# Start-up reordering: four separate first x tiles, value/output weight turning moved into slot 2, new staging PSUM banks, first two score units drained before the main loop

A Trainium2 kernel in raw Bass, reviewed for correctness before it was run.

## The reference

~~~python
import numpy as np
import jax
import jax.numpy as jnp
def _softmax(x, axis=-1):
    return jax.nn.softmax(x, axis=axis)
def _gelu(x):
    return jax.nn.gelu(x, approximate=True)
def _silu(x):
    return jax.nn.silu(x)
def _sigmoid(x):
    return jax.nn.sigmoid(x)
def _layernorm(x, axis=-1, eps=1e-05):
    m = jnp.mean(x, axis=axis, keepdims=True)
    v = jnp.var(x, axis=axis, keepdims=True)
    return (x - m) / jnp.sqrt(v + eps)
def _scatter_add(tgt, idx, src, axis=0):
    return tgt.at[idx].add(src)
def _segment_sum(src, seg, n):
    return jax.ops.segment_sum(src, seg, n)
kernel_name = 'mk_sandwich_d1_jaxref_r4_ea11cb'
def setup_inputs(seed: int=0):
    np.random.seed(seed)
    _w = jnp.asarray
    def _L0_attn_setup():
        import jax, jax.numpy as jnp
        import numpy as np
        D = 256
        K_LOW1 = D // 4
        K_LOW2 = D // 4
        def mix_precision_matmul(x, w):
            d = x.shape[-1]
            w1 = w[:K_LOW1]
            wh = w[K_LOW1:d - K_LOW2]
            w2 = w[d - K_LOW2:]
            y1 = jnp.matmul(x[..., :K_LOW1].astype(jnp.float16), w1.astype(jnp.float16)).astype(jnp.float32)
            yh = jnp.matmul(x[..., K_LOW1:d - K_LOW2], wh)
            y2 = jnp.matmul(x[..., d - K_LOW2:].astype(jnp.float16), w2.astype(jnp.float16)).astype(jnp.float32)
            return y1 + yh + y2
        key = jax.random.key(seed)
        k1, k2, k3, k4 = jax.random.split(key, 4)
        B, N, d = (8, 512, D)
        x = jax.random.normal(k1, (B, N, d), dtype=jnp.float32)
        weight_qkv = jax.random.normal(k2, (d, 3 * d), dtype=jnp.float32) * d ** (-0.5)
        out_w = jax.random.normal(k3, (d, d), dtype=jnp.float32) * d ** (-0.5)
        out_b = jax.random.normal(k4, (d,), dtype=jnp.float32) * 0.01
        return {'x': x, 'weight_qkv': weight_qkv, 'out_w': out_w, 'out_b': out_b}
    _L0_attn_in = _L0_attn_setup()
    def _L0_ffn_setup():
        import jax, jax.numpy as jnp
        import numpy as np
        DIM = 256
        def _reference_tuple_inner(x, W_r, W_k, W_v, mu_r, mu_k):
            B, T, C = x.shape
            x_prev = jnp.concatenate([jnp.zeros((B, 1, C), x.dtype), x[:, :-1, :]], axis=1)
            xr = mu_r * x + (1.0 - mu_r) * x_prev
            xk = mu_k * x + (1.0 - mu_k) * x_prev
            r = jax.nn.sigmoid(jnp.einsum('btc,dc->btd', xr, W_r))
            k = jnp.einsum('btc,dc->btd', xk, W_k)
            k_act = jnp.square(jax.nn.relu(k))
            out = r * jnp.einsum('btc,dc->btd', k_act, W_v)
            new_state = x[:, -1, :]
            return (out, new_state)
        key = jax.random.key(seed)
        ks = jax.random.split(key, 6)
        B, T, C = (8, 512, DIM)
        x = jax.random.normal(ks[0], (B, T, C), dtype=jnp.float32)
        s = 1.0 / np.sqrt(C)
        W_r = jax.random.uniform(ks[1], (C, C), jnp.float32, -s, s)
        W_k = jax.random.uniform(ks[2], (C, C), jnp.float32, -s, s)
        W_v = jax.random.uniform(ks[3], (C, C), jnp.float32, -s, s)
        mu_r = jax.random.uniform(ks[4], (C,), jnp.float32)
        mu_k = jax.random.uniform(ks[5], (C,), jnp.float32)
        return {'x': x, 'W_r': W_r, 'W_k': W_k, 'W_v': W_v, 'mu_r': mu_r, 'mu_k': mu_k}
    _L0_ffn_in = _L0_ffn_setup()
    _d = {'L0_attn_x': _L0_attn_in['x'], 'L0_attn_weight_qkv': _L0_attn_in['weight_qkv'], 'L0_attn_out_w': _L0_attn_in['out_w'], 'L0_attn_out_b': _L0_attn_in['out_b'], 'L0_ffn_W_r': _L0_ffn_in['W_r'], 'L0_ffn_W_k': _L0_ffn_in['W_k'], 'L0_ffn_W_v': _L0_ffn_in['W_v'], 'L0_ffn_mu_r': _L0_ffn_in['mu_r'], 'L0_ffn_mu_k': _L0_ffn_in['mu_k']}
    _x0 = _d['L0_attn_x']
    _d['L0_attn_x'] = jax.random.normal(jax.random.fold_in(jax.random.key(seed), 1), (4, 2048, 256), dtype=_x0.dtype)
    del _x0
    return _d
def reference(L0_attn_x, L0_attn_weight_qkv, L0_attn_out_w, L0_attn_out_b, L0_ffn_W_r, L0_ffn_W_k, L0_ffn_W_v, L0_ffn_mu_r, L0_ffn_mu_k):
    def _L0_attn_ref(x, weight_qkv, out_w, out_b):
        import jax, jax.numpy as jnp
        import numpy as np
        D = 256
        K_LOW1 = D // 4
        K_LOW2 = D // 4
        def mix_precision_matmul(x, w):
            d = x.shape[-1]
            w1 = w[:K_LOW1]
            wh = w[K_LOW1:d - K_LOW2]
            w2 = w[d - K_LOW2:]
            y1 = jnp.matmul(x[..., :K_LOW1].astype(jnp.float16), w1.astype(jnp.float16)).astype(jnp.float32)
            yh = jnp.matmul(x[..., K_LOW1:d - K_LOW2], wh)
            y2 = jnp.matmul(x[..., d - K_LOW2:].astype(jnp.float16), w2.astype(jnp.float16)).astype(jnp.float32)
            return y1 + yh + y2
        d = x.shape[-1]
        qkv = mix_precision_matmul(x, weight_qkv)
        q, k, v = jnp.split(qkv, 3, axis=-1)
        q = q / jnp.sqrt(jnp.asarray(d, dtype=q.dtype))
        qk = jnp.einsum('bqd,bkd->bqk', q, k)
        s = jax.nn.softmax(qk, axis=-1)
        y = jnp.einsum('bqk,bkd->bqd', s, v)
        return jnp.matmul(y, out_w.T) + out_b
    def _L0_ffn_ref(x, W_r, W_k, W_v, mu_r, mu_k):
        import jax, jax.numpy as jnp
        import numpy as np
        DIM = 256
        def _reference_tuple_inner(x, W_r, W_k, W_v, mu_r, mu_k):
            B, T, C = x.shape
            x_prev = jnp.concatenate([jnp.zeros((B, 1, C), x.dtype), x[:, :-1, :]], axis=1)
            xr = mu_r * x + (1.0 - mu_r) * x_prev
            xk = mu_k * x + (1.0 - mu_k) * x_prev
            r = jax.nn.sigmoid(jnp.einsum('btc,dc->btd', xr, W_r))
            k = jnp.einsum('btc,dc->btd', xk, W_k)
            k_act = jnp.square(jax.nn.relu(k))
            out = r * jnp.einsum('btc,dc->btd', k_act, W_v)
            new_state = x[:, -1, :]
            return (out, new_state)
        return _reference_tuple_inner(x, W_r, W_k, W_v, mu_r, mu_k)[0]
    x = L0_attn_x
    x = x + _layernorm(_L0_attn_ref(_layernorm(x, axis=-1), L0_attn_weight_qkv, L0_attn_out_w, L0_attn_out_b), axis=-1)
    x = x + _layernorm(_L0_ffn_ref(_layernorm(x, axis=-1), L0_ffn_W_r, L0_ffn_W_k, L0_ffn_W_v, L0_ffn_mu_r, L0_ffn_mu_k), axis=-1)
    return x
_drawn_inputs = setup_inputs
def setup_inputs(seed=0):
    import zlib
    import numpy as np
    out = dict(_drawn_inputs(seed))
    spreads = {}
    factors = {}
    for name, (base, spread) in spreads.items():
        noise = np.random.default_rng([zlib.crc32(name.encode()), seed]).standard_normal(out[name].shape)
        drawn = base * np.exp(spread * noise) if base else spread * noise
        out[name] = jnp.asarray(drawn.astype(out[name].dtype))
    for name, factor in factors.items():
        out[name] = (out[name] * factor).astype(out[name].dtype)
    return out
~~~

## The kernel before

This version passed the check below.

Parts that the change does not touch are left out, as marked.

~~~python
from contextlib import ExitStack
import concourse.bass as bass
from concourse import mybir
F32 = mybir.dt.float32
F32R = mybir.dt.float32r
F16 = mybir.dt.float16
ALU = mybir.AluOpType
ACT = mybir.ActivationFunctionType
AX = mybir.AxisListType
P = 128
BLK = 512
EPS = 1e-5
LN2 = 0.6931471805599453
def sandwich(nc, x, w_qkv, out_w, out_b, w_r, w_k, w_v, mu_r, mu_k, out):
    NB, N, D = x.shape
    LOW = D // 4
    HALVES = D // P
    NJ = N // BLK
    NT = BLK // P
    NC = N // BLK
    NKT = N // P
    RT = 2
    ROWS = RT * P
    UNITS = RT * NC
    PER = N // ROWS
    H = NB * PER
    STEPS = NKT // UNITS
    RING = 3
    assert D == 2 * P and N % BLK == 0 and NJ == 4 and NT == 4 and UNITS == 8 and PER == 2 * NJ
    X_EXP = 11
    A_EXP = 15
    Q_EXP = X_EXP + A_EXP - 11
    P_EXP = 15
    W_EXP = 15
    MIX_EXP = 11
    LEAST = 2.0 ** -20
    SCALE = float(D) ** -0.5
    EXP = (4, 8)
    HIGH = (6, 9)
    LOWER = (7, 10)
    FIRST_EXP = (7, 8)
    FIRST_HIGH = (7, 9)
    FIRST_LOWER = (7, 10)
    TURN_P = (7, 11)
    INVERT = 10
    VALUES = 15
    LOAD_RES = 17
    Y_HIGH = 23
    Y_LOW = 23
    PROJECT = 25
    ATTEND = 25
    ATT_RSQRT = 26
    ATT_NORM = 26
    RESIDUAL = 27
    RES_STATS = 28
    RES_RSQRT = 31
    MIX_IN = 31
    TURN = 33
    XT = 33
    DIFF = 33
    MIX = (36, 37)
    SPLIT = 39
    SPLIT_LOW = 39
    RECEPT = 42
    KEYS = 42
    RECEPT_OUT = 45
    SQUARE = 44
    SQUARE_LOW = 44
    FEED = 47
    GATE = 47
    GATE_STATS = 48
    GATE_RSQRT = 48
    GATE_NORM = 49
    FINISH = 50
    STORE = 55
    QUERY = -6
    Q_HIGH = -6
    Q_LOW = -3
    PREP, PREP_EVERY = 10, 12
    PREP_LOAD, PREP_STATS, PREP_RSQRT, PREP_NORM, PREP_HIGH, PREP_LOWER, PREP_TURN = -8, 0, 1, 2, 4, 6, 7
    SLOTS = UNITS * (H - 1) + STORE + 1
    DRAIN = H - 1
# ... lines 83 to 86 left out
    with ctx:
        def sb(name, shape, dt=F32):
            return ctx.enter_context(nc.sbuf_tensor(name, shape, dt))
        def sem(name):
            return ctx.enter_context(nc.semaphore(name))
        def bank(name):
            return ctx.enter_context(nc.psum_tensor(name, [P, BLK], F32))
        ident = sb("ident", [P, P])
        twos = sb("twos", [P, P])
        OUT, KEY, REC, VAL = range(4)
# ... lines 97 to 106 left out
        PEAKS = 7
# ... lines 108 to 181 left out
        S = [bank(f"S{i}") for i in range(RING)]
        Y = [bank(f"Y{i}") for i in range(2)]
        M = [bank(f"M{i}") for i in range(3)]
        QUERY_BANK = TURN_BANK = M[0]
        REC_BANK = FEED_BANK = M[1]
        KEY_BANK = OUT_BANK = M[2]
        def f32(ap):
            return ap.bitcast(F32)
        def pair(ap):
            return ap.rearrange("p (t d) -> p t d", t=2)
        def folded(tile):
            return tile[:, :, :] if tile is relu else pair(tile[:, :])
        def unit(h, u):
            return (u % RT, u // RT) if h == 0 else divmod(u, NC)
        def at(k, offset):
            h, rest = divmod(k - offset, UNITS)
            return h if rest == 0 and 0 <= h < H else None
        def begun(k, offset):
            return min(max((k - offset) // UNITS + 1, 0), H)
        def exp_at(k, first, later):
            for t in range(RT):
                h = at(k, first[t])
                if h == 0:
                    return h, t
                h = at(k, later[t])
                if h is not None and h > 0:
                    return h, t
            return None
        def prep(k, offset):
            for b in range(1, NB):
                for i in range(NJ):
                    if (b - 1) * PER * UNITS + PREP + PREP_EVERY * i + offset == k:
                        return b * NJ + i
            return None
        qk_in = sem("qk_in"); vo_in = sem("vo_in"); w_in = sem("w_in"); vec_in = sem("vec_in")
        ident_zero = sem("ident_zero"); ident_made = sem("ident_made"); consts_made = sem("consts_made")
        w_half_made = sem("w_half_made"); w_rounded = sem("w_rounded"); w_turned = sem("w_turned")
        w_copied = sem("w_copied"); qk_multiplied = sem("qk_multiplied"); out_multiplied = sem("out_multiplied")
        peak_made = sem("peak_made"); peak_summed = sem("peak_summed"); sum_kept = sem("sum_kept")
        w_inv_made = sem("w_inv_made"); w_scale_made = sem("w_scale_made"); kappa_made = sem("kappa_made")
        qk_hi_made = sem("qk_hi_made"); qk_lo_made = sem("qk_lo_made")
        val_kept = sem("val_kept"); row_norms = sem("row_norms"); peaks_made = sem("peaks_made")
        peaks_turned = sem("peaks_turned"); peak_kept = sem("peak_kept"); diag_made = sem("diag_made")
        peaks_spread = sem("peaks_spread"); top_made = sem("top_made"); mix_top_made = sem("mix_top_made")
        inv_top_made = sem("inv_top_made"); weight_scale_made = sem("weight_scale_made")
        row_square_made = sem("row_square_made"); inv_row_made = sem("inv_row_made"); parts_made = sem("parts_made")
        scales_made = sem("scales_made"); feed_part_made = sem("feed_part_made"); sum_inverted = sem("sum_inverted")
        w_hi_made = sem("w_hi_made"); w_lo_made = sem("w_lo_made")
        x_in = [sem(f"x_in{i}") for i in range(2)]
        pre_stats = sem("pre_stats"); pre_moments = sem("pre_moments"); pre_eps = sem("pre_eps")
        pre_rstd = sem("pre_rstd"); pre_normed = sem("pre_normed")
        plane_hi_made = sem("plane_hi_made"); plane_lo_made = sem("plane_lo_made")
        xt_in = [sem(f"xt_in{i}") for i in range(NC)]
        q_done = sem("q_done"); q_hi_made = sem("q_hi_made"); q_lo_made = sem("q_lo_made")
        s_done = sem("s_done"); s_copied = sem("s_copied"); max_made = sem("max_made"); bias_made = sem("bias_made")
        exp_made = sem("exp_made"); p_hi_made = sem("p_hi_made"); p_lo_made = sem("p_lo_made")
        pt_in = [sem(f"pt_in{i}") for i in range(RT)]
        pv_done = sem("pv_done"); y_hi_made = sem("y_hi_made"); y_lo_made = sem("y_lo_made")
        inv_made = sem("inv_made"); o_done = sem("o_done"); att_made = sem("att_made")
        res_in = [sem(f"res_in{i}") for i in range(2)]
        stored = [sem(f"stored{i}") for i in range(2)]
# ... lines 243 to 254 left out
        g_stats = sem("g_stats"); g_moments = sem("g_moments"); g_eps_added = sem("g_eps_added")
        g_mean_turned = sem("g_mean_turned"); g_rstd_made = sem("g_rstd_made"); g_shift_made = sem("g_shift_made")
        g_normed = sem("g_normed"); out_made = sem("out_made")
        waited = sem("waited")
        stage = f32(pt_hi[:, 1].rearrange("p k q -> p (k q)"))
        stage_qkv = [stage[:, 0:3 * D], stage[:, 3 * D:6 * D]]
        stage_w = f32(pt_lo[:, 1].rearrange("p k q -> p (k q)")).rearrange("p (w h c) -> p w h c", w=4, h=HALVES)
        w_half = probs[:, 1, 0:3 * D // 2].bitcast(F16)
        turned_w = res.rearrange("p i t c -> p (i t c)").rearrange("p (w h c) -> p w h c", w=4, h=HALVES)
        QK_COLS, V_COLS = slice(0, 2 * D), slice(2 * D, 3 * D)
        STAGED = (out_w, w_k, w_r, w_v)
        QK_BANK, FOLD_BANK, PEAK_BANK = Y[1], M[2], M[0]
        TURN_BANKS = [S[0], S[1], S[2], M[2], M[1], Y[1], Y[0]]
        WEIGHTS = ((REC, TURN_BANKS[5]), (OUT, FOLD_BANK), (KEY, TURN_BANKS[4]), (VAL, relu))
        block = ctx.enter_context(nc.Block())
        @block.sync
        def _(sp):
            def load_x(n):
                b, i = divmod(n, NJ)
                to, done = xs[:, n % 2], x_in[n % 2]
                sp.dma_start(to[:, :, 0:LOW], xb[b, i, :, :, D - LOW:D]).then_inc(done, 16)
                sp.dma_start(to[:, :, LOW:2 * LOW], xb[b, i, :, :, 0:LOW]).then_inc(done, 16)
                sp.dma_start(to[:, :, 2 * LOW:D], xb[b, i, :, :, LOW:D - LOW]).then_inc(done, 16)
            def reload_x(n):
                sp.wait_ge(plane_lo_made, n - 1)
                load_x(n)
            def load_qkv(cols, done):
                sp.dma_start(stage_qkv[0][0:LOW, cols], w_qkv[D - LOW:D, cols]).then_inc(done, 16)
                sp.dma_start(stage_qkv[0][LOW:P, cols], w_qkv[0:LOW, cols]).then_inc(done, 16)
                sp.dma_start(stage_qkv[1][:, cols], w_qkv[LOW:D - LOW, cols]).then_inc(done, 16)
            def turn_planes(n):
                b, i = divmod(n, NJ)
                kts = slice(i * NT, (i + 1) * NT)
                if b >= 2 and i == 0:
                    sp.wait_ge(s_done, (b - 1) * PER * UNITS)
                sp.wait_ge(plane_lo_made, n + 1)
                sp.dma_start_transpose(turned[:, b % 2, kts].rearrange("p k l t -> p (k l) t"),
                                       planes[:, b % 2, kts].rearrange("p k l d -> p (k l d)")).then_inc(xt_in[i], 16)
            def turn_probs(h, t):
                a, cols = h % 2, slice(t * P, (t + 1) * P)
                if h == 1 and t == 0:
                    sp.wait_ge(w_turned, 7)
                if h >= 2 and t == 0:
                    sp.wait_ge(pv_done, h - 1)
                sp.wait_ge(p_hi_made, h * RT + t + 1)
                sp.dma_start_transpose(pt_hi[:, a, :, cols], p_hi[:, t, :]).then_inc(pt_in[t], 16)
                sp.wait_ge(p_lo_made, h * RT + t + 1)
                sp.dma_start_transpose(pt_lo[:, a, :, cols], p_lo[:, t, :]).then_inc(pt_in[t], 16)
            def load_residual(h):
                if h >= 2:
                    sp.wait_ge(res_made, (h - 1) * RT)
                sp.dma_start(x_res[:, h % 2], xh[h]).then_inc(res_in[h % 2], 16)
            def store(h):
                sp.wait_ge(out_made, (h + 1) * RT)
                sp.dma_start(oh[h], gate[:, h % 2]).then_inc(stored[h % 2], 16)
            load_qkv(QK_COLS, qk_in)
            load_x(0)
            load_x(1)
            load_qkv(V_COLS, vo_in)
            for i, w in enumerate(STAGED):
                sp.dma_start(stage_w[:, i], w.rearrange("(h p) c -> p h c", p=P)).then_inc(vo_in if i == 0 else w_in, 16)
            turn_planes(0)
            reload_x(2)
            turn_planes(1)
            reload_x(3)
            sp.dma_start(bias_row[:, :], out_b.rearrange("(a n) -> a n", a=1).broadcast_to([P, D])).then_inc(vec_in, 16)
            for i, m in enumerate((mu_r, mu_k)):
                for h in range(HALVES):
                    sp.dma_start(mu[:, i, h:h + 1], m[h * P:(h + 1) * P].rearrange("(p a) -> p a", a=1)).then_inc(vec_in, 16)
            turn_planes(2)
            turn_planes(3)
            for k in range(SLOTS):
                for t in range(RT):
                    if (h := at(k, TURN_P[t])) is not None:
                        turn_probs(h, t)
                if (n := prep(k, PREP_TURN)) is not None:
                    turn_planes(n)
                if (n := prep(k, PREP_LOAD)) is not None:
                    reload_x(n)
                if (h := at(k, STORE)) is not None:
                    store(h)
                if (h := at(k, LOAD_RES)) is not None:
                    load_residual(h)
            for i in range(2):
                sp.wait_ge(stored[i], H // 2 * 16)
        @block.gpsimd
        def _(pool):
# ... lines 342 to 445 left out
            def finish(h):
                for t in range(RT):
                    pool.wait_ge(g_normed, h * RT + t + 1)
                    pool.tensor_tensor(gate[:, h % 2, t, :], gate[:, h % 2, t, :], res[:, h % 4, t, :],
                                       ALU.add).then_inc(out_made, 1)
            for n in range(NJ):
                pre_rsqrt(n)
            for k in range(SLOTS):
# ... lines 454 to 476 left out
        def _(act):
            def copy(out_, in_, scale=1.0):
                return act.activation(out_, in_, ACT.Copy, scale=scale)
            def round_weights(i, cols, loaded, loads):
                act.wait_ge(loaded, loads * 16)
                copy(w_half[:, cols], stage_qkv[0][:, cols]).then_inc(w_half_made, 1)
                act.wait_ge(w_half_made, i + 1)
                copy(stage_qkv[0][:, cols], w_half[:, cols]).then_inc(w_rounded, 1)
            def weight_turned(i, scale=1.0):
                act.wait_ge(w_turned, i + 1)
                copy(turned_w[:, i], pair(TURN_BANKS[i][:, :]), scale).then_inc(w_copied, 1)
            def row_norms_of():
                act.wait_ge(w_in, (len(STAGED) - 1) * 16)
                for e in range(HALVES):
                    act.activation(square[:, e, :], stage_w[:, KEY, e], ACT.Square,
                                   accum_out=peaks[:, ROW_0 + e:ROW_0 + e + 1]).then_inc(row_norms, 1)
            def keep_val():
                act.wait_ge(w_turned, 7)
                copy(relu[:, :, :], pair(TURN_BANKS[6][:, :])).then_inc(val_kept, 1)
            def weight_high(i):
                w, from_ = WEIGHTS[i]
                act.wait_ge(weight_scale_made, 1)
                act.activation(wt_hi[:, w], folded(from_), ACT.Identity,
                               scale=weight_scale_of[:, w:w + 1]).then_inc(w_hi_made, 1)
            def qk_high():
                act.wait_ge(w_scale_made, 1)
                act.activation(qk_hi[:, :, :], pair(QK_BANK[:, :]), ACT.Identity, scale=w_scale[:, 0:1]).then_inc(qk_hi_made, 1)
            def planes_high(n):
                b, i = divmod(n, NJ)
                if b >= 2 and i == 0:
                    act.wait_ge(pv_done, (b - 1) * PER)
                act.wait_ge(pre_normed, (n + 1) * NT)
                copy(planes[:, b % 2, i * NT:(i + 1) * NT, 0:2, :],
                     xs[:, n % 2].rearrange("p t (l d) -> p t l d", l=2)).then_inc(plane_hi_made, 1)
            def query_high(h):
                act.wait_ge(q_done, h + 1)
                if h >= 2:
                    act.wait_ge(s_done, (h - 1) * UNITS)
                copy(q_hi[:, h % 2], pair(QUERY_BANK[:, :]), 2.0 ** -Q_EXP).then_inc(q_hi_made, 1)
            def exponents(h, t):
                act.wait_ge(bias_made, h * RT + t + 1)
                if t == 0 and h >= 4:
                    act.wait_ge(att_made, (h - 3) * RT)
                act.activation(probs[:, t, :], probs[:, t, :], ACT.Exp, bias=exp_bias[:, t:t + 1],
                               scale=kappa[:, 0:1], accum_out=row_sum[:, h % 4, t:t + 1]).then_inc(exp_made, 1)
            def probs_high(h, t):
# ... lines 523 to 531 left out
            def attention_norm(h):
                act.wait_ge(a_shift_made, h + 1)
                for t in range(RT):
                    act.activation(att[:, h % 2, t, :], att[:, h % 2, t, :], ACT.Identity, bias=ashift[:, t:t + 1],
                                   scale=arstd[:, t:t + 1]).then_inc(att_normed, 1)
            def mix_in_out(h):
# ... lines 538 to 562 left out
                    act.wait_ge(val_done, h)
                act.activation(square[:, :, :], relu[:, :, :], ACT.Square, scale=key_scale[:, 0:1]).then_inc(sq_made, 1)
                act.activation(sq_hi[:, :, :], relu[:, :, :], ACT.Square, scale=key_scale[:, 0:1]).then_inc(sq_hi_made, 1)
            def gate_norm(h):
                act.wait_ge(g_shift_made, h + 1)
                for t in range(RT):
                    act.activation(gate[:, h % 2, t, :], gate[:, h % 2, t, :], ACT.Identity, bias=gshift[:, t:t + 1],
                                   scale=grstd[:, t:t + 1]).then_inc(g_normed, 1)
            round_weights(0, QK_COLS, qk_in, 3)
            weight_turned(0)
            weight_turned(1)
            planes_high(0)
            round_weights(1, V_COLS, vo_in, 4)
            qk_high()
            weight_turned(2)
            weight_turned(3)
            planes_high(1)
            query_high(0)
            planes_high(2)
            planes_high(3)
            for k in range(SLOTS):
                if (h := at(k, Y_HIGH)) is not None:
                    attended_high(h)
                if (ht := exp_at(k, FIRST_EXP, EXP)) is not None:
                    exponents(*ht)
                if (ht := exp_at(k, FIRST_HIGH, HIGH)) is not None:
                    probs_high(*ht)
                if (h := at(k, ATT_NORM)) is not None and h < DRAIN:
                    attention_norm(h)
                if (h := at(k, XT)) is not None:
                    mix_in_out(h)
                if (h := at(k, RECEPT_OUT)) is not None:
                    receptance(h)
# ... lines 596 to 603 left out
                if (n := prep(k, PREP_HIGH)) is not None:
                    planes_high(n)
                if k == 3:
                    row_norms_of()
                    keep_val()
                if k in (11, 13):
                    weight_high(k - 11)
                    weight_high(k - 10)
        @block.vector
        def _(dve):
            def pre_stats_of(n):
                i = n % 2
                dve.wait_ge(x_in[i], (n // 2 + 1) * 48)
                for t in range(NT):
                    dve.bn_stats(pst[:, i, t, :], xs[:, i, t, :]).then_inc(pre_stats, 1)
            def pre_moments_of(n):
                i = n % 2
                dve.wait_ge(pre_stats, (n + 1) * NT)
                dve.sem_inc(waited, 1)
                for t in range(NT):
                    dve.bn_aggr(pmv[:, i, t, :], pst[:, i, t, :]).then_inc(pre_moments, 1)
            def pre_norm(n):
                i = n % 2
                dve.wait_ge(pre_rstd, n + 1)
                for t in range(NT):
                    o = xs[:, i, t, :]
                    dve.tensor_scalar(o, o, pmv[:, i, t, 0:1], prstd[:, i, t:t + 1],
                                      ALU.subtract, ALU.mult).then_inc(pre_normed, 1)
            def planes_low(n):
                b, i = divmod(n, NJ)
                kts = slice(i * NT, (i + 1) * NT)
                dve.wait_ge(plane_hi_made, n + 1)
                dve.tensor_tensor(planes[:, b % 2, kts, 2, :], xs[:, n % 2, :, P:D], planes[:, b % 2, kts, 1, :],
                                  ALU.subtract).then_inc(plane_lo_made, 1)
            def weight_scale():
                dve.wait_ge(qk_multiplied, 1)
                dve.tensor_reduce(w_peak[:, :], QK_BANK[:, :], AX.X, ALU.max, apply_absolute_value=True).then_inc(peak_made, 1)
            def weight_factors():
                dve.wait_ge(peak_summed, 1)
                dve.tensor_scalar(w_sum[:, :], PEAK_BANK[:, 0:1], 1e-30, None, ALU.max).then_inc(sum_kept, 1)
                dve.wait_ge(sum_kept, 1)
                dve.reciprocal(w_inv[:, :], w_sum[:, :]).then_inc(w_inv_made, 1)
                dve.tensor_scalar(kappa[:, :], w_sum[:, :], SCALE * 2.0 ** -22, None, ALU.mult).then_inc(kappa_made, 1)
                dve.tensor_scalar(minus_kappa[:, :], w_sum[:, :], -SCALE * 2.0 ** -22, None, ALU.mult).then_inc(kappa_made, 1)
                dve.wait_ge(w_inv_made, 1)
                dve.tensor_scalar(w_scale[:, :], w_inv[:, :], 2.0 ** A_EXP, None, ALU.mult).then_inc(w_scale_made, 1)
            def qk_low():
                dve.wait_ge(qk_hi_made, 1)
                dve.scalar_tensor_tensor(out=qk_lo[:, :, :], in0=pair(QK_BANK[:, :]), scalar=w_scale[:, 0:1],
# ... lines 653 to 658 left out
            def peaks_of():
                dve.wait_ge(w_in, (len(STAGED) - 1) * 16)
                dve.tensor_reduce(peaks[:, KEY:VAL + 1], stage_w[:, KEY:VAL + 1].rearrange("p w h c -> p w (h c)"), AX.X,
                                  ALU.max, apply_absolute_value=True).then_inc(peaks_made, 1)
                dve.tensor_reduce(peaks[:, MU:MU + 1], mu.rearrange("p i h -> p (i h)"), AX.X, ALU.max,
# ... lines 664 to 682 left out
            def query_low(h):
                dve.wait_ge(q_hi_made, h + 1)
                dve.scalar_tensor_tensor(out=q_lo[:, h % 2], in0=pair(QUERY_BANK[:, :]), scalar=2.0 ** -Q_EXP,
                                         in1=q_hi[:, h % 2], op0=ALU.mult, op1=ALU.subtract).then_inc(q_lo_made, 1)
            def score_out(k):
                h, u = divmod(k, UNITS)
                t, c = unit(h, u)
                dve.wait_ge(s_done, k + 1)
# ... lines 691 to 724 left out
            def attention_stats(h):
                for t in range(RT):
                    dve.wait_ge(att_made, h * RT + t + 1)
                    dve.bn_stats(ast[:, t, :], att[:, h % 2, t, :]).then_inc(a_stats, 1)
                dve.wait_ge(a_stats, (h + 1) * RT)
                dve.sem_inc(waited, 1)
                for t in range(RT):
                    dve.bn_aggr(amv[:, t, :], ast[:, t, :]).then_inc(a_moments, 1)
            def residual_stats(h):
                for t in range(RT):
                    dve.wait_ge(res_made, h * RT + t + 1)
                    dve.bn_stats(rst[:, t, :], res[:, h % 4, t, :]).then_inc(r_stats, 1)
                dve.wait_ge(r_stats, (h + 1) * RT)
                dve.sem_inc(waited, 1)
                for t in range(RT):
                    dve.bn_aggr(rmv[:, t, :], rst[:, t, :]).then_inc(r_moments, 1)
            def mix_in(h):
                dve.wait_ge(r_rstd_made, h + 1)
                for t in range(RT):
                    dve.tensor_scalar(att[:, h % 2, t, :], res[:, h % 4, t, :], rmv[:, t, 0:1], rrstd[:, t:t + 1],
                                      ALU.subtract, ALU.mult).then_inc(mix_in_made, 1)
            def mix(h, i):
# ... lines 747 to 752 left out
            def gated(h):
# ... lines 754 to 756 left out
                dve.wait_ge(val_done, h + 1)
                dve.scalar_tensor_tensor(out=gate[:, h % 2], in0=rec[:, :, :], scalar=1.0, in1=pair(FEED_BANK[:, :]),
                                         op0=ALU.add, op1=ALU.mult).then_inc(gated_made, 1)
            def gated_stats(h):
                dve.wait_ge(gated_made, h + 1)
                for t in range(RT):
                    dve.bn_stats(gst[:, t, :], gate[:, h % 2, t, :]).then_inc(g_stats, 1)
                dve.wait_ge(g_stats, (h + 1) * RT)
                dve.sem_inc(waited, 1)
                for t in range(RT):
                    dve.bn_aggr(gmv[:, t, :], gst[:, t, :]).then_inc(g_moments, 1)
            def add_attention(h):
# ... lines 769 to 771 left out
                for t in range(RT):
                    dve.wait_ge(att_normed, h * RT + t + 1)
                    dve.tensor_tensor(res[:, h % 4, t, :], x_res[:, h % 2, t, :], att[:, h % 2, t, :],
                                       ALU.add).then_inc(res_made, 1)
            def differences(h):
# ... lines 777 to 788 left out
            def finish(h):
                for t in range(RT):
                    dve.wait_ge(g_normed, h * RT + t + 1)
                    dve.tensor_tensor(gate[:, h % 2, t, :], gate[:, h % 2, t, :], res[:, h % 4, t, :],
                                       ALU.add).then_inc(out_made, 1)
            def attention_norm(h):
                dve.wait_ge(a_rstd_made, h + 1)
                for t in range(RT):
                    o = att[:, h % 2, t, :]
                    dve.tensor_scalar(o, o, amv[:, t, 0:1], arstd[:, t:t + 1], ALU.subtract, ALU.mult).then_inc(att_normed, 1)
            def gate_norm(h):
                dve.wait_ge(g_rstd_made, h + 1)
                for t in range(RT):
                    o = gate[:, h % 2, t, :]
                    dve.tensor_scalar(o, o, gmv[:, t, 0:1], grstd[:, t:t + 1], ALU.subtract, ALU.mult).then_inc(g_normed, 1)
            pre_stats_of(0)
            pre_moments_of(0)
            pre_stats_of(1)
            pre_norm(0)
            weight_scale()
            planes_low(0)
            weight_factors()
            pre_moments_of(1)
            pre_norm(1)
            qk_low()
            planes_low(1)
            pre_stats_of(2)
            pre_moments_of(2)
            query_low(0)
            pre_norm(2)
            planes_low(2)
            pre_stats_of(3)
            pre_moments_of(3)
            dve.wait_ge(kappa_made, 2)
            pre_norm(3)
            planes_low(3)
            dve.wait_ge(vec_in, (1 + 2 * HALVES) * 16)
            for k in range(SLOTS):
                if k < H * UNITS:
                    score_out(k)
                if (h := at(k, Y_LOW)) is not None:
                    attended_low(h)
                if (ht := exp_at(k, FIRST_LOWER, LOWER)) is not None:
                    probs_low(*ht)
                if (h := at(k, ATTEND)) is not None:
                    attention(h)
                    attention_stats(h)
                if (h := at(k, ATT_NORM)) is not None and h >= DRAIN:
                    attention_norm(h)
                if (h := at(k, RESIDUAL)) is not None and h >= DRAIN:
                    add_attention(h)
# ... lines 840 to 864 left out
                if (n := prep(k, PREP_STATS)) is not None:
                    pre_stats_of(n)
                    pre_moments_of(n)
                if (n := prep(k, PREP_NORM)) is not None:
                    pre_norm(n)
                if (n := prep(k, PREP_LOWER)) is not None:
                    planes_low(n)
                if k == 4:
                    peaks_of()
# ... lines 874 to 881 left out
        def _(pe):
            def three(out_, a_hi, a_lo, b_hi, b_lo, start, stop):
                pe.matmul(out_, a_hi, b_hi, start=start, stop=False)
                pe.matmul(out_, a_hi, b_lo, start=False, stop=False)
                return pe.matmul(out_, a_lo, b_hi, start=False, stop=stop)
            def queries(h):
                b, i = divmod(h, PER)
                pe.wait_ge(xt_in[i // 2], 16 * (b + 1))
                kts = slice(i * RT, (i + 1) * RT)
                low, high, rest = (turned[:, b % 2, kts, l, :] for l in range(3))
                for m in range(HALVES):
                    cols = slice(m * P, (m + 1) * P)
                    to = pair(QUERY_BANK[:, :])[:, m, :]
                    pe.matmul(to, qk_hi[:, 0, cols], low, start=True, stop=False)
                    pe.matmul(to, qk_lo[:, 0, cols], low, start=False, stop=False)
# ... lines 897 to 900 left out
            def scores(k):
# ... lines 902 to 916 left out
                pe.matmul(to, q_hi[:, h % 2, 1, rows], rest, start=False, stop=False)
                pe.matmul(to, q_lo[:, h % 2, 1, rows], high, start=False, stop=True).then_inc(s_done, 1)
            def attend(h, kt):
                b = h // PER
# ... lines 921 to 936 left out
                pe.matmul(to[:, 1, :], high, p_l, start=False, stop=False, skip_group_check=True)
                mm = pe.matmul(to[:, 1, :], rest, p_h, start=False, stop=final, skip_group_check=True)
                if final:
                    mm.then_inc(pv_done, 1)
            def by_rows(to, a_hi, a_lo, w, done):
                for t in range(RT):
                    rows = slice(t * P, (t + 1) * P)
                    for e in range(HALVES):
                        mm = three(to[:, t * D:(t + 1) * D], a_hi[:, e, rows], a_lo[:, e, rows],
                                   wt_hi[:, w, e, :], wt_lo[:, w, e, :], e == 0, e == HALVES - 1)
                mm.then_inc(done, 1)
            def project_out(h, k):
                pe.wait_ge(y_lo_made, h + 1)
# ... lines 950 to 956 left out
            def turn_mix_in(h, k):
                pe.wait_ge(mix_in_made, (h + 1) * RT)
                pe.wait_ge(q_lo_made, begun(k, QUERY))
                for e in range(HALVES):
                    for t in range(RT):
                        mm = pe.transpose(TURN_BANK[:, e * ROWS + t * P:e * ROWS + (t + 1) * P],
                                          att[:, h % 2, t, e * P:(e + 1) * P], ident[:, :])
                mm.then_inc(mix_in_turned, 1)
            def receptance(h):
# ... lines 966 to 982 left out
            sources = [[stage_qkv[e][:, w * D:(w + 1) * D] for e in range(HALVES)] for w in range(3)]
            sources += [[stage_w[:, w, e] for e in range(HALVES)] for w in range(4)]
            def turn_weight(i):
                for h in range(HALVES):
                    for e in range(HALVES):
                        mm = pe.transpose(TURN_BANKS[i][:, h * D + e * P:h * D + (e + 1) * P],
                                          sources[i][e][:, h * P:(h + 1) * P], ident[:, :])
                mm.then_inc(w_turned, 1)
            def multiply_weights(a, b, to, done):
                pe.wait_ge(w_copied, b + 1)
                for e in range(HALVES):
                    for h in range(HALVES):
                        mm = pe.matmul(to[:, e * D:(e + 1) * D], turned_w[:, a, h, e * P:(e + 1) * P],
                                       turned_w[:, b, h, :], start=h == 0, stop=h == HALVES - 1)
                mm.then_inc(done, 1)
            pe.wait_ge(ident_made, 2)
            pe.wait_ge(w_rounded, 1)
            turn_weight(0)
            turn_weight(1)
            multiply_weights(0, 1, QK_BANK, qk_multiplied)
            pe.wait_ge(peak_made, 1)
            pe.matmul(PEAK_BANK[:, 0:1], twos[:, :], w_peak[:, :], start=True, stop=True).then_inc(peak_summed, 1)
            pe.wait_ge(w_rounded, 2)
            turn_weight(2)
            turn_weight(3)
            pe.wait_ge(qk_lo_made, 1)
            queries(0)
            for k in range(SLOTS):
                if k == 2:
                    pe.wait_ge(w_copied, 3)
                if k < H * UNITS:
                    scores(k)
                for v in range(UNITS):
                    if (h := at(k, VALUES + v)) is not None:
                        for kt in range(STEPS * v, STEPS * (v + 1)):
                            attend(h, kt)
                if (h := at(k, PROJECT)) is not None:
                    project_out(h, k)
                if (h := at(k, TURN)) is not None:
                    turn_mix_in(h, k)
                if (h := at(k, RECEPT)) is not None:
                    receptance(h)
                if (h := at(k, KEYS)) is not None:
                    mix_keys(h, k)
                if (h := at(k, FEED)) is not None:
                    feed(h)
                if (h := at(k, QUERY)) is not None and h >= 1:
                    pe.wait_ge(q_lo_made, h)
                    if (turned_before := begun(k, TURN)) > 0:
                        pe.wait_ge(xt_made, turned_before)
                    if h == 2:
                        pe.wait_ge(top_made, 1)
                    queries(h)
                if k == 2:
                    multiply_weights(2, 3, FOLD_BANK, out_multiplied)
                    pe.wait_ge(w_in, (len(STAGED) - 1) * 16)
                    for i in range(4, 7):
                        turn_weight(i)
                if k == 6:
                    pe.wait_ge(peaks_made, 3)
                    pe.wait_ge(row_norms, HALVES)
                    pe.wait_ge(q_lo_made, begun(k, QUERY))
                    pe.transpose(PEAK_BANK[0:PEAKS, 0:P], peaks[:, :], ident[:, :]).then_inc(peaks_turned, 1)
                if k == 9:
                    pe.wait_ge(diag_made, 1)
                    pe.matmul(PEAK_BANK[:, 0:PEAKS], twos[0:PEAKS, :], peak_diag[:, :], start=True,
                              stop=True).then_inc(peaks_spread, 1)
_INS = ["L0_attn_x", "L0_attn_weight_qkv", "L0_attn_out_w", "L0_attn_out_b", "L0_ffn_W_r", "L0_ffn_W_k",
        "L0_ffn_W_v", "L0_ffn_mu_r", "L0_ffn_mu_k"]
def kernel(**inputs):
# ... lines 1053 to 1057 left out
    for name in _INS:
        a = np.ascontiguousarray(inputs[name])
        arrays[f"in_{name}"] = a
        args.append(nc.dram_tensor(f"in_{name}", a.shape, mybir.dt.from_np(a.dtype), kind="ExternalInput").ap())
    shape = arrays["in_L0_attn_x"].shape
    out = nc.dram_tensor("out_x", shape, F32, kind="ExternalOutput").ap()
    sandwich(nc, *args, out)
    r = run_bass_kernel_spmd(nc, [arrays], core_ids=[0])
    return r.results[0]["out_x"]
~~~

## The change

The change shortens the start-up. All four row blocks of the first batch are loaded at once, two into `xs` and two into `gate` and `att`, which stay idle until much later, with one load semaphore per block. Rounding of the value columns and turning of them and `out_w` leave the path to the first queries and scores; the turning runs in slot 2, on banks that are free by then. The vector engine interleaves statistics, normalisation and splitting of the blocks more tightly, and drains the first two score units before entering the slot loop.

~~~diff
--- before.py
+++ after.py
@@ -226,9 +226,9 @@
         inv_top_made = sem("inv_top_made"); weight_scale_made = sem("weight_scale_made")
         row_square_made = sem("row_square_made"); inv_row_made = sem("inv_row_made"); parts_made = sem("parts_made")
         scales_made = sem("scales_made"); feed_part_made = sem("feed_part_made"); sum_inverted = sem("sum_inverted")
         w_hi_made = sem("w_hi_made"); w_lo_made = sem("w_lo_made")
-        x_in = [sem(f"x_in{i}") for i in range(2)]
+        x_in = [sem(f"x_in{i}") for i in range(NJ)]
         pre_stats = sem("pre_stats"); pre_moments = sem("pre_moments"); pre_eps = sem("pre_eps")
         pre_rstd = sem("pre_rstd"); pre_normed = sem("pre_normed")
         plane_hi_made = sem("plane_hi_made"); plane_lo_made = sem("plane_lo_made")
         xt_in = [sem(f"xt_in{i}") for i in range(NC)]
@@ -263,21 +263,24 @@
         turned_w = res.rearrange("p i t c -> p (i t c)").rearrange("p (w h c) -> p w h c", w=4, h=HALVES)
         QK_COLS, V_COLS = slice(0, 2 * D), slice(2 * D, 3 * D)
         STAGED = (out_w, w_k, w_r, w_v)
         QK_BANK, FOLD_BANK, PEAK_BANK = Y[1], M[2], M[0]
-        TURN_BANKS = [S[0], S[1], S[2], M[2], M[1], Y[1], Y[0]]
+        TURN_BANKS = [S[0], S[1], Y[0], M[1], M[1], Y[1], Y[0]]
+        first = [xs[:, 0], xs[:, 1], gate.rearrange("p i t d -> p (i t) d"), att.rearrange("p i t d -> p (i t) d")]
         WEIGHTS = ((REC, TURN_BANKS[5]), (OUT, FOLD_BANK), (KEY, TURN_BANKS[4]), (VAL, relu))
+        def rows_of(n):
+            return first[n] if n < NJ else xs[:, n % 2]
         block = ctx.enter_context(nc.Block())
         @block.sync
         def _(sp):
             def load_x(n):
                 b, i = divmod(n, NJ)
-                to, done = xs[:, n % 2], x_in[n % 2]
+                to, done = rows_of(n), x_in[n % NJ]
                 sp.dma_start(to[:, :, 0:LOW], xb[b, i, :, :, D - LOW:D]).then_inc(done, 16)
                 sp.dma_start(to[:, :, LOW:2 * LOW], xb[b, i, :, :, 0:LOW]).then_inc(done, 16)
                 sp.dma_start(to[:, :, 2 * LOW:D], xb[b, i, :, :, LOW:D - LOW]).then_inc(done, 16)
             def reload_x(n):
-                sp.wait_ge(plane_lo_made, n - 1)
+                sp.wait_ge(plane_lo_made, NJ if n < NJ + 2 else n - 1)
                 load_x(n)
             def load_qkv(cols, done):
                 sp.dma_start(stage_qkv[0][0:LOW, cols], w_qkv[D - LOW:D, cols]).then_inc(done, 16)
                 sp.dma_start(stage_qkv[0][LOW:P, cols], w_qkv[0:LOW, cols]).then_inc(done, 16)
@@ -306,23 +309,25 @@
                 sp.dma_start(x_res[:, h % 2], xh[h]).then_inc(res_in[h % 2], 16)
             def store(h):
                 sp.wait_ge(out_made, (h + 1) * RT)
                 sp.dma_start(oh[h], gate[:, h % 2]).then_inc(stored[h % 2], 16)
+            def load_weight(i):
+                sp.dma_start(stage_w[:, i], STAGED[i].rearrange("(h p) c -> p h c", p=P)).then_inc(vo_in if i == 0 else w_in, 16)
             load_qkv(QK_COLS, qk_in)
-            load_x(0)
-            load_x(1)
+            for n in range(NJ):
+                load_x(n)
             load_qkv(V_COLS, vo_in)
-            for i, w in enumerate(STAGED):
-                sp.dma_start(stage_w[:, i], w.rearrange("(h p) c -> p h c", p=P)).then_inc(vo_in if i == 0 else w_in, 16)
+            load_weight(0)
             turn_planes(0)
-            reload_x(2)
+            load_weight(1)
             turn_planes(1)
-            reload_x(3)
+            load_weight(2)
+            load_weight(3)
+            turn_planes(2)
             sp.dma_start(bias_row[:, :], out_b.rearrange("(a n) -> a n", a=1).broadcast_to([P, D])).then_inc(vec_in, 16)
             for i, m in enumerate((mu_r, mu_k)):
                 for h in range(HALVES):
                     sp.dma_start(mu[:, i, h:h + 1], m[h * P:(h + 1) * P].rearrange("(p a) -> p a", a=1)).then_inc(vec_in, 16)
-            turn_planes(2)
             turn_planes(3)
             for k in range(SLOTS):
                 for t in range(RT):
                     if (h := at(k, TURN_P[t])) is not None:
@@ -506,9 +511,9 @@
                 if b >= 2 and i == 0:
                     act.wait_ge(pv_done, (b - 1) * PER)
                 act.wait_ge(pre_normed, (n + 1) * NT)
                 copy(planes[:, b % 2, i * NT:(i + 1) * NT, 0:2, :],
-                     xs[:, n % 2].rearrange("p t (l d) -> p t l d", l=2)).then_inc(plane_hi_made, 1)
+                     rows_of(n).rearrange("p t (l d) -> p t l d", l=2)).then_inc(plane_hi_made, 1)
             def query_high(h):
                 act.wait_ge(q_done, h + 1)
                 if h >= 2:
                     act.wait_ge(s_done, (h - 1) * UNITS)
@@ -571,16 +576,16 @@
             round_weights(0, QK_COLS, qk_in, 3)
             weight_turned(0)
             weight_turned(1)
             planes_high(0)
-            round_weights(1, V_COLS, vo_in, 4)
             qk_high()
-            weight_turned(2)
-            weight_turned(3)
             planes_high(1)
             query_high(0)
             planes_high(2)
             planes_high(3)
+            round_weights(1, V_COLS, vo_in, 4)
+            weight_turned(2)
+            weight_turned(3)
             for k in range(SLOTS):
                 if (h := at(k, Y_HIGH)) is not None:
                     attended_high(h)
                 if (ht := exp_at(k, FIRST_EXP, EXP)) is not None:
@@ -612,11 +617,11 @@
         @block.vector
         def _(dve):
             def pre_stats_of(n):
                 i = n % 2
-                dve.wait_ge(x_in[i], (n // 2 + 1) * 48)
+                dve.wait_ge(x_in[n % NJ], (n // NJ + 1) * 48)
                 for t in range(NT):
-                    dve.bn_stats(pst[:, i, t, :], xs[:, i, t, :]).then_inc(pre_stats, 1)
+                    dve.bn_stats(pst[:, i, t, :], rows_of(n)[:, t, :]).then_inc(pre_stats, 1)
             def pre_moments_of(n):
                 i = n % 2
                 dve.wait_ge(pre_stats, (n + 1) * NT)
                 dve.sem_inc(waited, 1)
@@ -625,16 +630,16 @@
             def pre_norm(n):
                 i = n % 2
                 dve.wait_ge(pre_rstd, n + 1)
                 for t in range(NT):
-                    o = xs[:, i, t, :]
+                    o = rows_of(n)[:, t, :]
                     dve.tensor_scalar(o, o, pmv[:, i, t, 0:1], prstd[:, i, t:t + 1],
                                       ALU.subtract, ALU.mult).then_inc(pre_normed, 1)
             def planes_low(n):
                 b, i = divmod(n, NJ)
                 kts = slice(i * NT, (i + 1) * NT)
                 dve.wait_ge(plane_hi_made, n + 1)
-                dve.tensor_tensor(planes[:, b % 2, kts, 2, :], xs[:, n % 2, :, P:D], planes[:, b % 2, kts, 1, :],
+                dve.tensor_tensor(planes[:, b % 2, kts, 2, :], rows_of(n)[:, :, P:D], planes[:, b % 2, kts, 1, :],
                                   ALU.subtract).then_inc(plane_lo_made, 1)
             def weight_scale():
                 dve.wait_ge(qk_multiplied, 1)
                 dve.tensor_reduce(w_peak[:, :], QK_BANK[:, :], AX.X, ALU.max, apply_absolute_value=True).then_inc(peak_made, 1)
@@ -808,24 +813,26 @@
             weight_scale()
             planes_low(0)
             weight_factors()
             pre_moments_of(1)
+            pre_stats_of(2)
+            qk_low()
             pre_norm(1)
-            qk_low()
+            pre_moments_of(2)
             planes_low(1)
-            pre_stats_of(2)
-            pre_moments_of(2)
+            pre_stats_of(3)
             query_low(0)
             pre_norm(2)
+            pre_moments_of(3)
             planes_low(2)
-            pre_stats_of(3)
-            pre_moments_of(3)
+            pre_norm(3)
+            score_out(0)
+            planes_low(3)
             dve.wait_ge(kappa_made, 2)
-            pre_norm(3)
-            planes_low(3)
+            score_out(1)
             dve.wait_ge(vec_in, (1 + 2 * HALVES) * 16)
             for k in range(SLOTS):
-                if k < H * UNITS:
+                if RT <= k < H * UNITS:
                     score_out(k)
                 if (h := at(k, Y_LOW)) is not None:
                     attended_low(h)
                 if (ht := exp_at(k, FIRST_LOWER, LOWER)) is not None:
@@ -1001,16 +1008,11 @@
             turn_weight(1)
             multiply_weights(0, 1, QK_BANK, qk_multiplied)
             pe.wait_ge(peak_made, 1)
             pe.matmul(PEAK_BANK[:, 0:1], twos[:, :], w_peak[:, :], start=True, stop=True).then_inc(peak_summed, 1)
-            pe.wait_ge(w_rounded, 2)
-            turn_weight(2)
-            turn_weight(3)
             pe.wait_ge(qk_lo_made, 1)
             queries(0)
             for k in range(SLOTS):
-                if k == 2:
-                    pe.wait_ge(w_copied, 3)
                 if k < H * UNITS:
                     scores(k)
                 for v in range(UNITS):
                     if (h := at(k, VALUES + v)) is not None:
@@ -1033,8 +1035,11 @@
                     if h == 2:
                         pe.wait_ge(top_made, 1)
                     queries(h)
                 if k == 2:
+                    pe.wait_ge(w_rounded, 2)
+                    turn_weight(2)
+                    turn_weight(3)
                     multiply_weights(2, 3, FOLD_BANK, out_multiplied)
                     pe.wait_ge(w_in, (len(STAGED) - 1) * 16)
                     for i in range(4, 7):
                         turn_weight(i)
~~~

## The check

The check is the build for the chip, then a run in the instruction-level simulator with its race detector on. The run must end, and the outputs must be finite and agree with the reference within bounds. The ways it can end:

A. it passes
B. a data race: two accesses to the same memory (SBUF, PSUM or DRAM) that nothing orders, a PSUM bank conflict among them
C. a semaphore race: a wait that different increments can meet, or an increment or clear that is not ordered with a wait and can change what the wait sees
D. deadlock or hang: instructions wait on each other for ever, whether the build finds the cycle, the simulator stops, or the run times out
E. NaN or inf turns up in an output or on the way
F. wrong values: finite, but they differ from the reference by more than the check allows
G. a read of memory that was never written or still holds another tile's data, or an access out of bounds
H. the build refuses the kernel: no space, an operand or instruction that the hardware rules do not allow, or a check of the builder such as low-precision accumulation
I. the chip stops the program with an error

## The review, before the run

**Load semaphores and x tiles.** `x_in` now has NJ entries. Each gets three DMAs (48) per batch, and the wait is `(n // NJ + 1) * 48`. Loads 4 and 5 wait for `plane_lo_made` >= 4, and load 6 waits for 5. Every earlier reader of `xs[:, n % 2]` and every earlier wait on that semaphore is finished by then. Safe.

**`gate` and `att` as staging.** Both views are [P, 4, 256], like `xs[:, i]`. ACT's last read (`planes_high(3)`) reaches DVE through `plane_hi_made` >= 4. `attention(0)` and `gated(0)` write in slots 25 and later. Safe.

**`pst`, `pmv`, `prstd` (two slots each).**
- `pre_stats_of(2)` follows `pre_norm(0)`, whose `pre_rstd` wait proves that the moments of block 0 were taken.
- `pre_moments_of(2)` follows `planes_low(0)`, whose `plane_hi_made` wait proves that `pre_norm(0)` finished.
- Block 3 against block 1 follows the same pattern.
- The counts 8, 12 and 16 on `pre_stats` are each met only by the intended increments.

**PSUM banks.**
- S[2] is no longer staged into, so dropping `pe.wait_ge(w_copied, 3)` is right.
- M[1] holds turns 3 and 4, and Y[0] holds turns 2 and 6. `multiply_weights(2, 3, ...)` waits for `w_copied` >= 4 before turns 4 to 6.
- Y[1] is free after `qk_lo_made`.
- S[0] and S[1] are free after `w_copied` >= 2.

**Deadlock.** At the end of slot 2 PE waits for `w_rounded` >= 2. ACT reaches that after `planes_high(3)`, which needs DVE's `pre_norm(3)`. Before it DVE needs nothing later from PE than `queries(0)`, for `query_low(0)`, and `score_out(0)` comes after it. There is no cycle. `vo_in` reaches 64 and `w_in` reaches 48.

**`w_half`, the place that deserves the least trust.** `w_half = probs[:, 1, 0:3 * D // 2].bitcast(F16)` is unchanged. V_COLS are fp16 columns 512 to 768, which are fp32 columns 256 to 384 of `probs[:, 1]`.

`round_weights(1, V_COLS, vo_in, 4)` writes those bytes, waits for `w_half_made`, and reads them back into `stage_qkv[0]`.

For head block 0, `unit(0, 1)` is (1, 0), so `score_out(1)` handles row tile 1, key block 0. `exponents` works in place on the whole of `probs[:, t, :]`. The drained scores must therefore land in `probs[:, 1, 0:512]`, which covers columns 256 to 384.

In the old version PE executed `pe.wait_ge(w_rounded, 2)` before `queries(0)`. Any `s_done` then implied that both roundings were complete. That wait was also, silently, the release of `w_half`.

Now it sits at the end of slot 2, after `scores(0)`, `scores(1)` and `scores(2)`. `score_out(1)` waits for `s_done` >= 2, and `planes_low(3)` just before it waits for `plane_hi_made` >= 4. The `kappa_made` wait concerns DVE's own work.

The last ACT event behind any of these is `planes_high(3)`, and ACT runs `round_weights(1, ...)` immediately after it. No path orders ACT's write and read of `w_half` against DVE's write of the scores. The Trainium skill's overview says that engines run independently and synchronise only through semaphores, so queue position on different engines is no protection.

The times also meet. After `plane_hi_made` reaches 4, DVE does one 512-element subtract and then the score copy. In the same interval ACT does two 256-element copies with a semaphore wait between them.

Without a detector, either the value weights take score bits or the scores take fp16 weight bits.

The remaining doubt is that part of `score_out` is not shown. A wait for `w_rounded` there would close this, but the old version had no need of one. `score_out(0)` writes `probs[:, 0]` and is clear.

**Numerics and build.** The arithmetic is unchanged. The new views use rearrangements already used on `res`. DMA into fp32 tiles is plain.

A 0.09, B 0.80, C 0.02, D 0.02, E 0.01, F 0.03, G 0.01, H 0.02, I 0.00
Forecast: B

## The result

The version failed with a data race.

~~~text
RaceCondition: Single-core race (core 0)
WRITE(probs) without proper synchronization with prior op WRITE(probs) which is Activation instruction #11, but this WRITE is only synchronized with Activation instructions through #10.
Prior Instruction I-2007 : ACT Activation wait:S[vo_in]>=64 out=[dt.float16@probs_set+4608:[[8192, 128], [1, 256]]] in=[dt.float32@pt_hi_set+2560:[[4096, 128], [1, 256]], 0, 1, 0] func=ActivationFunctionType.Copy  update:S[w_half_made]++1
Current Instruction I-3434 : DVE TensorScalarPtr wait:S[s_done]>=2 out=[dt.float32@probs_set+2048:[[4096, 128], [1, 512]], dt.float32@chunk_max_set+4:[[8, 128], [1, 1]]] in=[dt.float32@S1_set:[[512, 128], [1, 512]], 1] op0=AluOpType.mult reverse0=False op1=AluOpType.max reverse1=False apply_transpose=False is_tensor_scalar_addr=False is_scalar_tensor_tensor=False is_tensor_tensor_scan=False negate_second_output=False  update:S[s_copied]++1
~~~

## The repair

A later version passed the same check. Against the failing version:

~~~diff
--- before.py
+++ after.py
@@ -253,19 +253,19 @@
         rec_done = sem("rec_done"); rec_made = sem("rec_made")
         val_done = sem("val_done"); gated_made = sem("gated_made")
         g_stats = sem("g_stats"); g_moments = sem("g_moments"); g_eps_added = sem("g_eps_added")
         g_mean_turned = sem("g_mean_turned"); g_rstd_made = sem("g_rstd_made"); g_shift_made = sem("g_shift_made")
         g_normed = sem("g_normed"); out_made = sem("out_made")
         waited = sem("waited")
         stage = f32(pt_hi[:, 1].rearrange("p k q -> p (k q)"))
         stage_qkv = [stage[:, 0:3 * D], stage[:, 3 * D:6 * D]]
         stage_w = f32(pt_lo[:, 1].rearrange("p k q -> p (k q)")).rearrange("p (w h c) -> p w h c", w=4, h=HALVES)
-        w_half = probs[:, 1, 0:3 * D // 2].bitcast(F16)
+        w_half = rec.rearrange("p t d -> p (t d)").bitcast(F16)[:, 0:3 * D]
         turned_w = res.rearrange("p i t c -> p (i t c)").rearrange("p (w h c) -> p w h c", w=4, h=HALVES)
         QK_COLS, V_COLS = slice(0, 2 * D), slice(2 * D, 3 * D)
         STAGED = (out_w, w_k, w_r, w_v)
         QK_BANK, FOLD_BANK, PEAK_BANK = Y[1], M[2], M[0]
         TURN_BANKS = [S[0], S[1], Y[0], M[1], M[1], Y[1], Y[0]]
         first = [xs[:, 0], xs[:, 1], gate.rearrange("p i t d -> p (i t) d"), att.rearrange("p i t d -> p (i t) d")]
         WEIGHTS = ((REC, TURN_BANKS[5]), (OUT, FOLD_BANK), (KEY, TURN_BANKS[4]), (VAL, relu))
         def rows_of(n):
             return first[n] if n < NJ else xs[:, n % 2]
~~~

## Why

**The shared bytes.** `w_half = probs[:, 1, 0:3 * D // 2].bitcast(F16)` puts the rounding scratch inside `probs[:, 1]`. With D = 256, `V_COLS` is fp16 columns 512 to 767, which are fp32 columns 256 to 383 of `probs[:, 1]`. `score_out(1)` belongs to head block 0. `unit(0, 1)` is (1, 0), so its output is row tile 1, key block 0, columns 0 to 511. The tool's addresses agree. In a row of 8192 fp16 elements, `probs_set+4608` is 4096 + 512. In a row of 4096 fp32 elements, `probs_set+2048` with length 512 covers 2048 to 2559. The ACT write is fp32 elements 2304 to 2431 of that range.

**Counting the ACT instructions.** From the new start-up order: the two copies of `round_weights(0, ...)` are 1 and 2, `weight_turned` is 3 and 4, `planes_high(0)` is 5, `qk_high` is 6, `planes_high(1)` is 7, `query_high(0)` is 8, `planes_high(2)` is 9 and `planes_high(3)` is 10. The first copy of `round_weights(1, V_COLS, vo_in, 4)` is 11. The message names #11 and says that DVE is synchronised only through #10. DVE knows #10 through `dve.wait_ge(plane_hi_made, n + 1)` in `planes_low(3)`, which comes before `score_out(1)` with only the `kappa_made` wait between them. Its own wait, `S[s_done]>=2`, adds nothing later from ACT, because PE now waits for `w_rounded` >= 2 only at the end of slot 2, after `scores(1)`.

**What the old order gave.** At least two paths covered these bytes. PE executed `pe.wait_ge(w_rounded, 2)` before `queries(0)`, so every `s_done` followed both roundings. ACT also ran `round_weights(1, ...)` before `qk_high()`, so `qk_hi_made`, then `qk_lo_made`, then `queries(0)` also followed them. The change moved the ACT call and the PE wait together, and all such paths went.

The second copy of `round_weights(1, ...)`, which reads `w_half` back, is equally unordered with `score_out(1)`. The tool stopped at the write, so no report shows the read.

**The repair.** It is one line: `w_half = rec.rearrange("p t d -> p (t d)").bitcast(F16)[:, 0:3 * D]`. The scratch leaves `probs` for `rec`, whose one use in the printed code is in `gated`, at slot 47, and which by its name the receptance stage fills. That stage sits at `RECEPT = 42` on PE and `RECEPT_OUT = 45` on ACT. PE reaches slot 42 only after its slot 2 wait for `w_rounded` >= 2, so the receptance matmuls follow both roundings. This cures the fault: the two unordered accesses no longer touch the same bytes. Nothing was added that hides the race. The rest of that diff is context.

**Other repairs, not run.** `dve.wait_ge(w_rounded, 2)` before `score_out(1)` should also order the two, at the price of making DVE wait for ACT. Putting the PE wait back before `queries(0)` alone would not do. In code order PE would wait there for `round_weights(1, ...)`, while ACT reaches that call only after `query_high(0)`, which waits for `q_done` from `queries(0)`. That is a deadlock.

**What is not settled.** The body of ACT's `receptance` and other parts of the kernel are left out, so its own wait, and that nothing uses `rec` earlier, are inferred from the later version passing. How often the two accesses would meet in time is not shown.

## On a chip

It could do harm on a chip: the Trainium skill's overview says that engines run in parallel and synchronise only through semaphores, and no semaphore orders this pair. By the code, a late ACT copy would put fp16 weight bits into scores, and a score write that falls between the two ACT copies would be copied back into the value weights. Whether the timing there makes them meet is not run.

## The review in hindsight

The forecast was right in letter and in place. The deciding step was to look at an unchanged line, `w_half = probs[:, 1, 0:3 * D // 2].bitcast(F16)`, work out columns 256 to 384, and list the last ACT event behind each DVE wait: "The last ACT event behind any of these is `planes_high(3)`". The tool's "through #10" is that same instruction.

One flaw is real. The review says of `pe.wait_ge(w_rounded, 2)`: "That wait was also, silently, the release of `w_half`". It names no other release. The old ACT order, with `round_weights(1, ...)` ahead of `qk_high()`, gave at least one more, through `qk_hi_made` and `qk_lo_made`. A reader of the review could conclude that restoring the PE wait before `queries(0)` is enough. With the new ACT order that would deadlock against `query_high(0)`.

## What to carry to other kernels

When a wait or a producer moves later, list every buffer it released, scratch views carved out of other tensors included, and ask which remaining wait releases each one. Work out the byte range of each alias and compare it with the first real write to the host tensor. For each such write, name the last instruction of the other engine that its waits, and the earlier waits on its own engine, imply: if the scratch use is even one instruction later in that engine's order, nothing orders it before that write. Moving the scratch to a tensor whose other uses are all ordered against the scratch use can be a one-line cure; check that order for each of them.
